# A change to a kernel

A Trainium2 kernel in raw Bass. Each change is traced through the code before it is run; then its result is given, and at the end why.

## The inputs

From the reference program:

~~~python
kernel_name = 'mk_gnn_resnorm_d1_gnn_r32_c59dbb'
_drawn_inputs = setup_inputs
def setup_inputs(seed: int=0):
    np.random.seed(seed)
    _w = jnp.asarray
    def _rec_inputs():
        import jax
        import jax.numpy as jnp
        _gk = jax.random.key(seed)
        x = -0.0003713 + 1 * jax.random.normal(jax.random.fold_in(_gk, 1), (3125, 256), jnp.float32)
        src = jax.random.randint(jax.random.fold_in(_gk, 2), (50000,), 0, 3125, jnp.int32)
        dst = jax.random.randint(jax.random.fold_in(_gk, 3), (50000,), 0, 3125, jnp.int32)
        _o = jnp.argsort(dst, stable=True)
        src = src[_o]
        dst = dst[_o]
        edge_type_8 = jax.random.randint(jax.random.fold_in(_gk, 12), (50000,), 0, 8, jnp.int32)
        return (x, src, dst, edge_type_8)
    x, src, dst, edge_type_8 = _rec_inputs()
    def _L0_gnn_setup():
        import jax, jax.numpy as jnp
        import numpy as np
        N, E = (50000, 25000)
        IN = HID = OUT = 256
        K = 3
        def _gcn_norm(edge_index, num_nodes):
            row, col = (edge_index[0], edge_index[1])
            deg = jax.ops.segment_sum(jnp.ones((edge_index.shape[1],), jnp.float32), col, num_segments=num_nodes)
            dis = jnp.where(deg > 0, jax.lax.rsqrt(jnp.maximum(deg, 1.0)), 0.0)
            return dis[row] * dis[col]
        def _tagconv(x, src, dst, norm, W, b):
            out = x @ W[0]
            h = x
            for k in range(1, K + 1):
                msg = norm[:, None] * h[src]
                h = jax.ops.segment_sum(msg, dst, num_segments=x.shape[0])
                out = out + h @ W[k]
            return out + b
        key = jax.random.key(seed)
        ks = jax.random.split(key, 9)
        s = 0.02
        return {'x': jax.random.normal(ks[0], (N, IN), dtype=jnp.float32), 'edge_index': jax.random.randint(ks[1], (2, E), 0, N, dtype=jnp.int32), 'edge_type': jax.random.randint(ks[2], (E,), 0, 8, dtype=jnp.int32), 'W1': jax.random.normal(ks[3], (K + 1, IN, HID), dtype=jnp.float32) * s, 'b1': jnp.zeros((HID,), dtype=jnp.float32), 'W2': jax.random.normal(ks[4], (K + 1, HID, HID), dtype=jnp.float32) * s, 'b2': jnp.zeros((HID,), dtype=jnp.float32), 'W3': jax.random.normal(ks[5], (K + 1, HID, OUT), dtype=jnp.float32) * s, 'b3': jnp.zeros((OUT,), dtype=jnp.float32)}
    _L0_gnn_all = _L0_gnn_setup()
    _L0_gnn_in = {k: v for k, v in _L0_gnn_all.items() if k in ('W1', 'b1', 'W2', 'b2', 'W3', 'b3')}
    del _L0_gnn_all
    return {'x': x, 'src': src, 'dst': dst, 'edge_type_8': edge_type_8, 'L0_gnn_W1': _L0_gnn_in['W1'], 'L0_gnn_b1': _L0_gnn_in['b1'], 'L0_gnn_W2': _L0_gnn_in['W2'], 'L0_gnn_b2': _L0_gnn_in['b2'], 'L0_gnn_W3': _L0_gnn_in['W3'], 'L0_gnn_b3': _L0_gnn_in['b3']}
def setup_inputs(seed=0):
    import zlib
    import numpy as np
    out = dict(_drawn_inputs(seed))
    spreads = {'L0_gnn_b1': (0.0, 0.544), 'L0_gnn_b2': (0.0, 0.1), 'L0_gnn_b3': (0.0, 0.1)}
    factors = {'L0_gnn_W1': 3.608}
    for name, (base, spread) in spreads.items():
        noise = np.random.default_rng([zlib.crc32(name.encode()), seed]).standard_normal(out[name].shape)
        drawn = base * np.exp(spread * noise) if base else spread * noise
        out[name] = jnp.asarray(drawn.astype(out[name].dtype))
    for name, factor in factors.items():
        out[name] = (out[name] * factor).astype(out[name].dtype)
    return out
~~~

## The kernel

This version passes the check below. Parts that the changes do not touch are left out, as marked.

~~~python
from contextlib import ExitStack
import concourse.bass as bass
from concourse import mybir
P = 128
N = 3125
E = 50000
F = 256
NT = 25
NP = NT * P
TAIL = N - (NT - 1) * P
EVEN = TAIL // 16 * 16
WIN = 128
GRAN = 16
GD = 5
GS = 4
# ... lines 16 to 22 left out
NTB = -(-N // GD) - BT
# ... lines 24 to 26 left out
TC = TAILAT - BT * GD
NQ = 3
QW = 5
QK = -(-BH // P)
HALF = 64
GH = 32
GV = 5
PG = 2
PW = PG * GV
PF = PW - 1
NPAIR = -(-(N - ND) // (PG * GH))
NE = NPAIR * PW
NR = NE + NTB
# ... lines 40 to 46 left out
SGW = 18
# ... lines 48 to 50 left out
HP = 125
# ... lines 52 to 54 left out
QB = 2 * QW + 1
MID = (GD - 1) / 2
VALID = MID * MID + 0.5
KEYS = NT * GD
BV = 8
NB = -(-NW // BV)
NO = 3
CST = 22
SPREAD = 17
RULED = 24
OUTSIDE = 4096.0
LONGER = {2: 5, 5: 10, 8: 15, 12: 20, 15: 25, 18: 30}
# ... lines 67 to 80 stand in the diff
VL = 2
RB = 4
SC = 64.0
SV = 16.0
EPS = 1e-5
XC = (0, 4, 8, 12, 17, 21, 25)
# ... lines 87 to 100 left out
I32 = mybir.dt.int32
# ... lines 102 to 111 left out
def schedule():
    out = [("P", 0, 3, t) for t in range(NT)]
    for L in range(3):
        for k in (2, 1, 0):
            done, at, turned, fresh = [], 0, 0, []
            steps = FIRST if (L, k) == (0, 2) else LONGER if (L, k) in LONG else LAST if (L, k) == (2, 0) else STEPS
            for i, t in enumerate(dense(L, k)):
# ... lines 119 to 123 left out
                    out += [("S", 0, k, tile_of(st)) for st in sequence(L, k)[at:steps.get(i, at)] if st % GV == 0]
                out.append(("P", L, k, t))
                if k == 0 and L < 2:
# ... lines 127 to 129 left out
                    turned = len(done)
# ... lines 131 to 134 left out
                        out.append(("P", L, k, tile_of(s)))
# ... lines 136 to 164 left out
    before = hops[:hops.index((L, k))]
    return NGA * len(before) + PF * sum(hop in LONG for hop in before)
def ring(sched):
    slots, use, before = list(range(NFIRST)), {}, {}
    out = {}
    for L, k, s in (it[1:] for it in sched if it[0] == "G"):
# ... lines 171 to 179 left out
def general_path(nc, x, edges, Ws, bb, vd, out, A8, bank, cst, dg, w, g, lnb, identf, onesf, S, s_msg):
# ... lines 181 to 226 left out
    def deg_pe(e, i, n0):
        e.wait_ge(S["s_lp"], i + n0 + 1)
        e.matmul(DG[:, 0:NT], oh[:, 0:P], oh[:, P:P + NT], start=False, stop=False,
                 skip_group_check=True).then_inc(S["s_ld"], 1)
# ... lines 231 to 244 left out
    def turned(t):
        for c in range(2):
            op("pe", lambda e, c=c: e.transpose(bank[6][:, c * P:(c + 1) * P], gt[:, c * P:(c + 1) * P],
                                                identf[:, :]))
        op("dve", lambda e: e.tensor_copy(gTs[:, :, t * P:(t + 1) * P],
                                          bank[6][:, 0:F].rearrange("p (c m) -> p c m", c=2)))
# ... lines 251 to 262 left out
    for L in range(3):
# ... lines 264 to 270 left out
        for k in (2, 1, 0):
            for q in range(NQ):
# ... lines 273 to 290 left out
                def hop_pe(e, i, n0, ms=s_msg[loops[0] - 1], tiles=tiles, accs=accs):
                    e.wait_ge(S["s_lp"], 2 * i + n0 + n0 - NCH + 2)
                    e.wait_ge(ms, i * 16 + 16)
                    for n, t in enumerate(tiles):
                        mm = e.matmul(accs[t], oh[:, n * P:(n + 1) * P], msg, start=False, stop=False,
                                      skip_group_check=True)
                    mm.then_inc(S["s_ld"], 1)
# ... lines 298 to 358 left out
def groups_of(i):
    last = [-1] + [(P * (j + 1) - 1) // GW for j in range(TD)] + [NG - 1]
    return list(range(last[i] + 1, last[i + 1] + 1)) if i < len(DENSE) else []
def trailing(sched, empty, split):
# ... lines 363 to 366 left out
    def ends():
        return [("V",) + it[1:] for it in waiting]
    for it in sched:
# ... lines 370 to 377 left out
        L, k, t = it[1:]
# ... lines 379 to 405 left out
def bass_tag_gnn_layernorm(nc, x, xt, table, heads, edges, Ws, bs, vd, vh, out):
# ... lines 407 to 411 left out
    for it in SCHED:
# ... lines 413 to 430 left out
    for L, k in HOPS:
# ... lines 432 to 436 left out
    with ExitStack() as ctx:
# ... lines 438 to 444 left out
        AT = sb("AT", [P, NT, TC + HALF], F16)
        V = [sb(f"V{i}", [P, NT, 512], F16) for i in range(2)]
        SG = sb("SG", [P, NE, GH], F8)
        KS = sb("KS", [P, NR], I32)
        KD = sb("KD", [P, NR], F16)
        found = sb("found", [4 * NPAIR, 1], F32)
        less = sb("less", [4 * NPAIR, 1], F32)
        per = sb("per", [NR, 8], F32)
        mid = sb("mid", [NR, 2], F32)
        tk = sb("tk", [P, 5, NTB], F32)
        GB = sb("GB", [P, NSLOT, 512], F16)
# ... lines 456 to 458 left out
        identf = sb("identf", [P, P], F32)
# ... lines 460 to 485 left out
        OB = w1[:, 0:NO * P * BV].rearrange("p (r u j v) -> p r u j v", r=NO, u=BV // VL, v=VL)
        iotaB = w1[:, 3072:3072 + P * VL].rearrange("p (j v) -> p j v", v=VL)
        KKb = w1[:, 3328:3328 + QK * P]
        OK = g2[:, 0:NO * KEYS * BV].rearrange("p (r u j v) -> p r u j v", r=NO, u=BV // VL, v=VL)
        KBb = g2[:, 3008:3008 + QK * P]
        v0 = V[0][:, :, :].rearrange("p a b -> p (a b)")
        g1 = gT[:, :, :, :, :].rearrange("p a b c d -> p (a b c d)")
        gb = GB[:, :, :].rearrange("p a b -> p (a b)")
        U2 = HV // VL
        OH = v0[0:HP, 6400:6400 + HV * HALF].rearrange("p (u j v) -> p u j v", u=U2, v=VL)
        OQ = v0[0:HP, 8192:8192 + HV * QB].rearrange("p (u j v) -> p u j v", u=U2, v=VL)
        OG = v0[0:HP, 8704:8704 + HV * 4 * NPAIR].rearrange("p (u j v) -> p u j v", u=U2, v=VL)
        iotaQ = gb[:, 0:QB * VL].rearrange("p (j v) -> p j v", v=VL)
        iotaG = gb[:, 64:64 + 4 * NPAIR * VL].rearrange("p (j v) -> p j v", v=VL)
        rules = gb[0:1, 2048:2048 + 16 * NR].bitcast(F32).rearrange("p (d r) -> p d r", r=NR)
        ruled = gb[0:8, 5632:5632 + 2 * NR].bitcast(F32)
        place = gb[0:NR, 4096:4096 + 2 * P].bitcast(F32)
# ... lines 503 to 509 stand in the diff
        hpf, hqf, hs = (tf[0:HP, 128 + 16 * i:128 + 16 * i + HV // 2].bitcast(F16) for i in range(3))
        upto = tf[0:HALF, 192:192 + QB]
        keys = (tf, g[:, 0:2, :].rearrange("p a b -> p (a b)"))
        bank = [ps(f"pb{i}", [P, 512], F32) for i in range(8)]
        bank_of, free, user = {}, [0, 1, 2, 5, 6], {}
        for e, (L, k, t) in p_of.items():
            few = (L, k) == (0, 2) or (L, k) == (0, 3) and not 10 <= t < 17
            if (L, k) == (0, 3) and t < len(PAIRED):
                b = PAIRED[t]
            elif (L, k, t) == (0, 2, 0) or k < 3 and t not in dense(L, k):
# ... lines 520 to 536 left out
        TB = bank[3:5]
        CB = bank[3]
        BB = bank[5:7]
# ... lines 540 to 543 left out
        S = {n: sem(n) for n in names}
# ... lines 545 to 547 left out
        s_x = [sem(f"s_x{i}") for i in range(len(XC) - 1)]
        s_ol = [sem(f"s_ol{i}") for i in range(RB)]
        s_msg = [sem(f"s_msg{i}") for i in range(9 * NQ)]
        s_gl = [sem(f"s_gl{i}") for i in range(QW + 1)]
# ... lines 552 to 576 left out
        def _(sp):
# ... lines 578 to 580 left out
            def keep(L, k, n):
# ... lines 582 to 584 left out
                if t < NT - 1:
                    sp.dma_start(vh[b][t * P:t * P + P, :], V[b][:, t, :]).then_inc(s_vd[b], 16)
                    return
                sp.dma_start(vh[b][t * P:t * P + HALF, 0:F], V[b][0:HALF, t, 0:F]).then_inc(s_vd[b], 16)
                sp.dma_start(vh[b][t * P:t * P + HALF, F:512], V[b][HALF:P, t, 0:F]).then_inc(s_vd[b], 16)
# ... lines 590 to 621 left out
            sp.dma_start(ruled, rules).then_inc(S["s_rl"], 16)
# ... lines 623 to 658 left out
        def _(pool):
            iota = dict(channel_multiplier=0, allow_small_or_imprecise_dtypes=True)
            pool.memset(ones16[:, :], 1.0).then_inc(S["s_cst"], 1)
            pool.iota(iotaB, pattern=[[1, P], [0, VL]], base=0, **iota).then_inc(S["s_cst"], 1)
            pool.iota(iotaQ, pattern=[[1, QB], [0, VL]], base=0, **iota).then_inc(S["s_cst"], 1)
            pool.memset(gb[0:HALF, 512:512 + 6 * P].bitcast(F32), 1.0).then_inc(S["s_cst"], 1)
            pool.wait_ge(S["s_cst"], 4)
            pool.affine_select(out=m_low, in_=m_low, compare_op=ALU.is_gt, fill=0.0, base=0,
                               pattern=[[1, P]], channel_multiplier=-1).then_inc(S["s_cst"], 1)
            pool.affine_select(out=m_from, in_=m_from, compare_op=ALU.is_ge, fill=0.0, base=0,
                               pattern=[[-1, P]], channel_multiplier=1).then_inc(S["s_cst"], 1)
            pool.affine_select(out=m_past, in_=m_past, compare_op=ALU.is_gt, fill=0.0, base=-HALF,
                               pattern=[[1, P]], channel_multiplier=-1).then_inc(S["s_cst"], 1)
            pool.wait_ge(S["s_cst"], 5)
            pool.affine_select(out=m_low, in_=m_low, compare_op=ALU.is_ge, fill=0.0, base=HALF,
                               pattern=[[-1, P]], channel_multiplier=1).then_inc(S["s_cst"], 1)
            for j, (step, first) in enumerate(((PG * GH, ND), (PG * GH, ND + PG * GH), (PG * GH, ND + GH),
                                               (GD, BT * GD))):
                pool.iota(iotaG[:, NPAIR * j:NPAIR * (j + 1), :], pattern=[[step, NPAIR], [0, VL]], base=first - JZ,
                          **iota).then_inc(S["s_cst"], 1)
            pool.iota(thr[:, 0, :], pattern=[[GD * P, QW]], base=0, channel_multiplier=GD,
                      allow_small_or_imprecise_dtypes=True).then_inc(S["s_cst"], 1)
            pool.memset(identf[:, :], 0.0).then_inc(S["s_cst"], 1)
            pool.wait_ge(S["s_cst"], 14)
            pool.tensor_scalar(thr[:, 1, :], thr[:, 0, :], MID, 0.0, ALU.add, ALU.add).then_inc(S["s_cst"], 1)
            pool.affine_select(out=identf[:, :], in_=identf[:, :], compare_op=ALU.not_equal, fill=1.0, base=0,
                               pattern=[[-1, P]], channel_multiplier=1).then_inc(S["s_cst"], 1)
            pool.iota(thS[:, :], pattern=[[-2, GD + 1]], base=GD, **iota).then_inc(S["s_cst"], 1)
# ... lines 687 to 693 left out
            pool.memset(onesf[:, :], 1.0).then_inc(S["s_cst"], 1)
# ... lines 695 to 698 left out
            pool.memset(mine, 0.0).then_inc(S["s_pc"], 1)
# ... lines 700 to 714 left out
            pool.iota(rules[:, 3, NE:NR], pattern=[[GD, NTB]], base=BT * GD, **iota).then_inc(S["s_pc"], 1)
# ... lines 716 to 726 left out
            for n, many in enumerate((float(E), 0.0, 17.0, float(E))):
                pool.memset(want[:, n:n + 1], many).then_inc(S["s_cst"], 1)
            steps5 = 0
            def done5(ins):
                nonlocal steps5
                steps5 += 1
                ins.then_inc(S["s_ps5"], 1)
                pool.wait_ge(S["s_ps5"], steps5)
            def factors():
                pool.wait_ge(S["s_dg"], 4)
                pool.wait_ge(S["s_c0"], 1)
                pool.tensor_scalar(cst[:, 1, :], cst[:, 0, :], SC, 0.0, ALU.mult, ALU.add).then_inc(S["s_cs"], 1)
                pool.tensor_scalar(cst[:, 7, :], dg[:, 7, :], 0.5 / SX, 0.0, ALU.mult, ALU.add).then_inc(S["s_sm"], 1)
                pool.tensor_scalar(cst[:, 3, :], dg[:, 5, :], 2.0 / SV, 0.0, ALU.mult, ALU.add).then_inc(S["s_cs"], 1)
                pool.tensor_scalar(cst[:, 4, :], dg[:, 5, :], 2.0 / (SV * SC), 0.0, ALU.mult,
                                   ALU.add).then_inc(S["s_cs"], 1)
                pool.memset(AT[:, :, TC + TAIL:TC + HALF], 0.0).then_inc(S["s_at0"], 1)
            def fetch_edges():
                pool.wait_ge(S["s_cp5"], 2)
# ... lines 746 to 752 stand in the diff
                pool.wait_ge(S["s_pc"], RULED + 1)
                done5(pool.tensor_scalar(mid[:, 1:2], mid[:, 0:1], per[:, 1:2], per[:, 7:8], ALU.mult, ALU.add))
                done5(pool.tensor_scalar(place, place, per[:, 2:3], mid[:, 1:2], ALU.mult, ALU.add))
                done5(pool.tensor_scalar(place, place, -1.0, 0.0, ALU.max, ALU.min))
                done5(pool.tensor_scalar(place, place, OUTSIDE, per[:, 3:4], ALU.mult, ALU.subtract))
# ... lines 758 to 765 stand in the diff
                pool.wait_ge(S["s_a2"], t + 1)
                if t >= RB:
                    pool.wait_ge(S["s_v"], t - RB + 1)
                pool.tensor_scalar(t1[0:r, t % RB, :], V[0][0:r, t, 0:F], SC, 0.0, ALU.mult,
                                   ALU.add).then_inc(S["s_hs64"], 1)
            pool.wait_ge(S["s_dg"], 3)
# ... lines 772 to 791 stand in the diff
                was = None
                for st in (it[3] for it in SCHED if it[:3] == ("G", L, k)):
                    for d, p in fetches(st):
                        slot, _, before = RING[fetched(L, k) + d]
                        if before not in (None, was):
                            name, count = free_of[before]
                            pool.wait_ge(S[name], count)
                        was = before
                        pool.indirect_dma_start(GB[:, slot, :], None, vh[vbuf[(L, k + 1)]][:, :],
# ... lines 801 to 804 left out
        def _(act):
            act.wait_ge(S["s_cst"], 1)
            act.activation(lnb[:, 0, 0:1], ones16[:, 0:1], ACT.Sign)
            act.wait_ge(S["s_w"], 16)
            act.activation(Whl[:, 0, :, 3, 0:F], W3, ACT.Copy, scale=SW).then_inc(S["s_whi"], 1)
            def x_high(c):
# ... lines 811 to 818 stand in the diff
                act.wait_ge(s_xl[u % RB], 16 * (u // RB + 1))
                act.activation(high, xr[:, u % RB, :], ACT.Copy, scale=SV).then_inc(S["s_wi"], 1)
                act.wait_ge(S["s_wi"], 2 * u + 1)
                if u >= 2:
                    act.wait_ge(S["s_wq"], u - 1)
                act.activation(scratch, high, ACT.Copy, scale=SC).then_inc(S["s_wi"], 1)
            def scale_start(k, t):
                act.wait_ge(S["s_pj"], s_no[(0, k, t)] + 1)
                acc = PB[pe_no[(0, k, t)]][:, 0:512 if t < NT - 1 else F]
                act.activation(acc, acc, ACT.Copy, scale=cst[:, 7, t:t + 1]).then_inc(S["s_pm"], 1)
# ... lines 829 to 832 left out
            act.wait_ge(S["s_cst"], 17)
# ... lines 834 to 839 left out
            act.wait_ge(S["s_cst"], 18)
            act.activation(lnb[:, 1, 0:2], onesf[:, :], ACT.Sqrt)
            act.wait_ge(S["s_gc"], 1)
            act.wait_ge(S["s_pc"], 3)
            act.activation(found[:, :], bank[5][0:4 * NPAIR, 0:1], ACT.Relu, bias=less[:, :]).then_inc(S["s_cp5"], 1)
            act.wait_ge(S["s_dg"], 1)
            act.activation(dg[:, 2, :], dg[:, 1, :], ACT.Sqrt).then_inc(S["s_sq"], 1)
            def kept(c):
                act.wait_ge(S["s_kt"], c + 1)
                act.activation(KBb[:, KQ * P * c:KQ * P * (c + 1)], TB[1][:, 0:KQ * P], ACT.Copy).then_inc(S["s_ka"], 1)
            kept(0)
            def columns(gi):
                n = min(GS, NW - gi * GS)
                act.wait_ge(S["s_vis"], gi + 1)
                z, at = (A8, gi * GW) if gi * GW < NC else (AT, gi * GW - NC)
                to = z[:, :, at:at + n * GD]
                act.activation(to.rearrange("p a (g w) -> p a g w", w=GD),
                               BB[gi % 2][:, 0:n * KEYS].rearrange("p (g a w) -> p a g w", a=NT, w=GD),
                               ACT.Copy, saturate=False).then_inc(S["s_ev"], 1)
            def last_rows(i):
                act.wait_ge(S["s_ev"], groups_of(i)[-1] + 1)
                if i == TD:
                    act.wait_ge(S["s_at0"], 1)
                    act.activation(AT[HALF:P, NT - 1, :], AT[0:HALF, NT - 1, :], ACT.Copy,
                                   scale=1.0 / SC).then_inc(S["s_at"], 1)
                    return
                act.activation(A8[HALF:P, NT - 1, i * P:(i + 1) * P], A8[0:HALF, NT - 1, i * P:(i + 1) * P], ACT.Copy,
                               scale=1.0 / SC, saturate=False).then_inc(S["s_at"], 1)
            def scaled(ms):
                act.wait_ge(S["s_nr"], turn(ms[0]) + 1)
                for m in ms:
                    ln = lnb[0:rows(order[(2, 0)][m]), spot(m), :]
                    y = g[0:rows(order[(2, 0)][m]), m % RB, :]
# ... lines 873 to 897 stand in the diff
                    continue
                if it[0] == "B":
                    if it[1] > max(max(gs) for gs in BEHIND_V.values()):
# ... lines 901 to 906 left out
                if it[0] == "T":
# ... lines 908 to 912 left out
                    act.activation(gT[:, t, :, 0, :], TB[j % 2][:, 0:F].rearrange("p (c m) -> p c m", c=2),
                                   ACT.Copy, scale=1.0 / SC).then_inc(S["s_th"], 1)
# ... lines 915 to 917 left out
                if (L, k) == (0, 3):
                    if what == "V":
                        act.wait_ge(S["s_ps"], (t | 1 if t < len(PAIRED) else t) + 1)
# ... lines 921 to 925 left out
                if what == "V":
# ... lines 927 to 935 left out
                    if k == 1 and L < 2 and n < 8:
                        act.wait_ge(S["s_vis"], NG)
                        act.wait_ge(S["s_s5"], 2 + -(-NE // SGW))
# ... lines 939 to 952 left out
                act.activation(t1[0:r, e % RB, :], lo, ACT.Copy, scale=sc).then_inc(S["s_a1"], 1)
                if k == 0 and by_queue(L + 1, t) and L < 2:
                    n = n_of[(L, k, t)]
                    act.wait_ge(S["s_yg"], x_no[(L + 1, t)] + 1)
                    act.activation(split[n % 2][:, :, 0, :], g[:, n % 2, :].rearrange("p (c m) -> p c m", c=2),
                                   ACT.Copy, scale=1.0 / SC).then_inc(S["s_yh"], 1)
# ... lines 959 to 977 left out
        def _(pe):
            def emptied(was):
                if was[1] > 0:
                    pe.wait_ge(S["s_v"], v_no[was] + 1)
# ... lines 982 to 989 stand in the diff
                    pe.wait_ge(S["s_ev"], gi - 1)
                for k in range(min(GS, NW - gi * GS)):
                    vis = GS * gi + k
                    b = vis // BV
                    if k == 0 or vis % BV == 0:
                        pe.wait_ge(S["s_ob"], 2 * b + 2)
                    mm = pe.matmul(BB[gi % 2][:, k * KEYS:(k + 1) * KEYS], OB[:, b % NO, vis % BV // VL, :, vis % VL],
                                   OK[:, b % NO, vis % BV // VL, :, vis % VL], start=(k == 0), stop=True, skip_group_check=True)
                mm.then_inc(S["s_vis"], 1)
            pe.wait_ge(S["s_cst"], 1)
            for i in range(HN):
                pe.wait_ge(S["s_oh"], 2 + (i >= 2 * (U2 // 2)))
                mm = pe.matmul(bank[0][0:HALF, 0:QB], OH[:, i // VL, :, i % VL], OQ[:, i // VL, :, i % VL],
                               start=(i == 0), stop=(i == HN - 1), skip_group_check=True)
            mm.then_inc(S["s_cnt"], 1)
            pe.wait_ge(S["s_cst"], 8)
            pe.wait_ge(S["s_up"], 1)
            for n, (m, a) in enumerate(((m_low, 1), (m_from, 0), (m_past, 2))):
                mm = pe.matmul(bank[7][:, 0:QW], m, upto[:, a:a + 2 * QW - 1:2], start=(n == 0), stop=(n == 2),
                               skip_group_check=True)
            mm.then_inc(S["s_cnt"], 1)
            pe.wait_ge(S["s_og"], 1)
            for i in range(HN):
                mm = pe.matmul(bank[5][0:4 * NPAIR, 0:1], OG[:, i // VL, :, i % VL], ones16[0:HP, 0:1], start=(i == 0),
                               stop=(i == HN - 1), skip_group_check=True)
            mm.then_inc(S["s_gc"], 1)
            def first_projection(t):
                e = pe_no[(0, 3, t)]
                if e in user and t >= len(PAIRED):
                    emptied(p_of[user[e]])
                if bank_of[e] > 4 and t >= len(PAIRED):
                    pe.wait_ge(S["s_ev"], len(groups_of(0)))
                pe.wait_ge(S["s_xd"], next(c for c in range(len(XC)) if t < XC[c]))
                acc = first_acc(t)
                r = P if t < NT - 1 else HALF
                for c in range(2):
                    for half, part in ((0, slice(0, F)), (0, slice(F, 512)), (1, slice(0, F))):
                        mm = pe.matmul(acc, gT[:, t, c, half, 0:r], Whl[:, 0, c, 3, part],
                                       start=(c == 0 and half == 0 and part.start == 0),
                                       stop=(c == 1 and half == 1), skip_group_check=True)
                mm.then_inc(S["s_ps"], 1)
            pe.wait_ge(S["s_wl"], 1)
            for t in range(6):
                first_projection(t)
            pe.wait_ge(S["s_pl5"], 2)
            pe.wait_ge(S["s_dw"], 3)
            for b in range(GD):
                for i in range(GD):
                    at = P * b - i + GD - 1
                    mm = pe.matmul(bank[7][:, b:b + GD * (QW - 1) + 1:GD], places[:, at:at + P], dgh[:, :, i],
                                   start=(b == 0 and i == 0), stop=(i == GD - 1), skip_group_check=True)
# ... lines 1041 to 1069 stand in the diff
                for m in range(2):
                    mm = pe.transpose(TB[1][:, m * P:m * P + NR], wf[0:NR, m * P:(m + 1) * P],
                                      identf[0:NR, 0:NR])
                mm.then_inc(S["s_t5"], 1)
            def tail(L, k, acc):
                t, at = NT - 1, (NT - 1) * P
                hi, lo = acc[0:HALF, 0:F], acc[HALF:P, 0:F]
                for c in range(2):
                    pe.matmul(hi, gT[:, t, c, 0, 0:HALF], Whl[:, L % 2, c, k, 0:F], start=(c == 0),
                              stop=(k == 3 and c == 1), skip_group_check=True)
                    pe.matmul(lo, gT[:, t, c, 0, 0:HALF], Whl[:, L % 2, c, k, F:512], start=(c == 0), stop=False,
                              skip_group_check=True)
                for c in range(2):
                    mm = pe.matmul(lo, gT[:, t, c, 1, 0:HALF], Whl[:, L % 2, c, k, 0:F], start=False,
                                   stop=(k == 3 and c == 1), skip_group_check=True)
                return mm
            def project(L, k, t, acc):
                for c in range(2):
                    pe.matmul(acc[:, :], gT[:, t, c, 0, :], Whl[:, L % 2, c, k, :], start=(c == 0), stop=False,
                              skip_group_check=True)
                    mm = pe.matmul(acc[:, F:512], gT[:, t, c, 1, :], Whl[:, L % 2, c, k, 0:F], start=False,
                                   stop=(k == 3 and c == 1), skip_group_check=True)
                return mm
            def started(k, t):
                e = pe_no[(0, k, t)]
                acc = PB[e]
# ... lines 1096 to 1102 stand in the diff
                r, high, low = (P, acc[:, :], slice(0, 512)) if t < NT - 1 else (HALF, acc[0:HALF, 0:F], slice(0, F))
                for c in range(2):
                    pe.matmul(high, gT[:, t, c, 0, 0:r], Whl[:, 0, c, k, low], start=(c == 0), stop=False,
                              skip_group_check=True)
                    if t == NT - 1:
                        pe.matmul(acc[HALF:P, 0:F], gT[:, t, c, 0, 0:r], Whl[:, 0, c, k, F:512], start=(c == 0),
                                  stop=False, skip_group_check=True)
                for c in range(2):
# ... lines 1111 to 1116 stand in the diff
                acc = bank[7]
                if st % GV == 0 and L == 0:
                    pe.wait_ge(S["s_pm"], s_no[(L, k, t)] + 1)
                elif st % GV == 0:
                    emptied(p_of[user[e]])
# ... lines 1122 to 1125 left out
                for j, (d, p) in enumerate(multiplied(st)):
                    if (L, k) == (0, 2):
                        pe.wait_ge(S["s_s5"], 3 + p // SGW)
                    slot, use, _ = RING[fetched(L, k) + d]
                    pe.wait_ge(s_gb[slot], 16 * use)
                    if t == NT - 1:
                        for m in range(2):
                            at = HALF * m + GH * j
                            mm = pe.matmul(acc[at:at + GH, 0:F], SG[:, p, :], GB[:, slot, F * m:F * (m + 1)],
                                           start=False, stop=last_step(st), skip_group_check=True)
                        continue
                    mm = pe.matmul(acc[GH * j:GH * j + GH, :], SG[:, p, :], GB[:, slot, :], start=False,
                                   stop=last_step(st), skip_group_check=True)
                mm.then_inc(S["s_ps" if last_step(st) else "s_gm"], 1)
            def work(it, within={}):
# ... lines 1141 to 1146 left out
                if it[0] == "T":
# ... lines 1148 to 1154 left out
                    elif j == 1:
                        pe.wait_ge(S["s_s5"], 2)
                    else:
                        pe.wait_ge(S["s_kb"], QK // KQ)
                    for c in range(2):
                        at = 2 + j % 2
                        mm = pe.transpose(TB[j % 2][:, c * P:(c + 1) * P], g[:, at, c * P:(c + 1) * P],
                                          identf[:, :])
                    mm.then_inc(S["s_tp"], 1)
# ... lines 1164 to 1166 left out
                if k < 3 and t not in dense(L, k):
                    reckon(L, k, t)
                    return
                if (L, k) == (0, 3):
# ... lines 1171 to 1178 stand in the diff
                elif e in user:
                    emptied(p_of[user[e]])
                if (L, k, t) == (0, 1, 0):
                    pe.wait_ge(S["s_ev"], NG)
# ... lines 1183 to 1186 left out
                elif k == 3:
                    pe.wait_ge(S["s_tl"], t_no[(L, t)] + 1)
                acc = PB[e]
                if L > 0:
                    mm = tail(L, k, acc) if t == NT - 1 else project(L, k, t, acc)
                if k < 3 and t == NT - 1:
                    src = V[vbuf[(L, k + 1)]]
                    if (L, k) == (0, 1):
                        pe.wait_ge(S["s_at"], len(DENSE))
                    for a in range(NT - 1):
                        for other in within.get(a, ()):
                            work(other)
                        pe.matmul(acc[0:HALF, 0:F], AT[:, a, TC:TC + HALF], src[:, a, 0:F], start=False, stop=False,
                                  skip_group_check=True)
                        pe.matmul(acc[HALF:P, 0:F], AT[:, a, TC:TC + HALF], src[:, a, F:512], start=False,
                                  stop=(a == NT - 2), skip_group_check=True)
                    mm = pe.matmul(acc[0:HALF, 0:F], AT[:, NT - 1, TC:TC + HALF], src[:, NT - 1, 0:F], start=False,
                                   stop=True, skip_group_check=True)
                elif k < 3:
                    src = V[vbuf[(L, k + 1)]]
                    coming = groups_of(t + 1) if (L, k) == (0, 2) else []
                    if (L, k) == (0, 2):
                        pe.wait_ge(S["s_ev"], groups_of(t)[-1] + 1)
# ... lines 1210 to 1215 stand in the diff
                        elif n % 3 == 0 and n // 3 < len(coming):
                            build(coming[n // 3])
                        if t == 0:
                            pe.wait_ge(S["s_v"], v_no[(L, k + 1, a)] + 1)
                        if a < NT - 1:
                            mm = pe.matmul(acc[:, :], A8[:, a, t * P:(t + 1) * P], src[:, a, :], start=False,
                                           stop=(n == NT - 1), skip_group_check=True)
# ... lines 1223 to 1225 left out
                        mm = pe.matmul(acc[:, 0:F], A8[:, a, t * P:(t + 1) * P], src[:, a, 0:F], start=False,
                                       stop=(n == NT - 1), skip_group_check=True)
                mm.then_inc(S["s_ps"], 1)
                reckon(L, k, t)
            def reckon(L, k, t):
                if (L, k, n_of[(L, k, t)]) == (2, 0, 13):
                    pe.wait_ge(S["s_ck"], 1)
                    pe.transpose(CB[0:17, 0:P], chk[:, 0:17], identf[:, :]).then_inc(S["s_pk"], 1)
# ... lines 1234 to 1240 left out
            for it in SCHED:
# ... lines 1242 to 1244 left out
                if k == 3 and it[1] == 0 and t >= AHEAD:
                    within.setdefault(t - AHEAD, []).append(it)
                elif k == 3 and it[1] > 0 and hop_over:
                    within.setdefault(LATER[sum(map(len, within.values()))], []).append(it)
                elif it[0] == "S":
                    place = MID_G if starts else LEAD if it[1:] == (0, 2, DENSE[1]) else MID_D
                    starts.append(it)
                    within.setdefault(place, []).append(it)
# ... lines 1253 to 1265 stand in the diff
            kk = 0
            def link(ins):
                nonlocal kk
                kk += 1
# ... lines 1270 to 1282 left out
            dve.wait_ge(S["s_cst"], 3)
# ... lines 1284 to 1294 left out
            dve.tensor_copy(upto, bank[0][0:HALF, 0:QB]).then_inc(S["s_up"], 1)
            dve.wait_ge(S["s_cnt"], 2)
            dve.tensor_scalar(idx[:, 0:QW], bank[7][:, 0:QW], -1.0, 0.0, ALU.add, ALU.max).then_inc(S["s_idx"], 1)
            dve.wait_ge(S["s_cst"], 12)
# ... lines 1299 to 1340 left out
            def kept(c):
                n = KQ * P
                dve.wait_ge(S["s_kt"], c + 1)
                dve.tensor_scalar(KKb[:, n * c:n * (c + 1)], TB[0][:, 0:n], MID - VALID, None,
                                  ALU.add).then_inc(S["s_kb"], 1)
            dve.wait_ge(S["s_cst"], 15)
# ... lines 1347 to 1371 left out
            dve.tensor_scalar(dg[:, 1, :], bank[7][:, 0:NT], 1.0, None, ALU.max).then_inc(S["s_dg"], 1)
            dve.tensor_copy(dg[:, 0, :], bank[7][:, 0:NT]).then_inc(S["s_dg"], 1)
            dve.wait_ge(S["s_dg"], 1)
            dve.reciprocal(dg[:, 3, :], dg[:, 1, :]).then_inc(S["s_dg"], 1)
# ... lines 1376 to 1385 left out
            dve.reciprocal(dg[:, 5, :], dg[:, 7, :]).then_inc(S["s_dg"], 1)
            kept(0)
            nb = 0
            def onehots(gi):
                nonlocal nb
                while nb < NB and BV * nb <= GS * (gi + 1) - 1:
                    if BV * nb % (KQ * P) == 0:
                        dve.wait_ge(S["s_kb"], BV * nb // (KQ * P) + 1)
                        dve.wait_ge(S["s_ka"], BV * nb // (KQ * P) + 1)
                    if nb >= NO:
                        dve.wait_ge(S["s_vis"], (BV * (nb - NO) + BV - 1) // GS + 1)
                    at = slice(BV * nb, BV * (nb + 1))
                    U = BV // VL
                    kb, kk_ = (z[:, at].rearrange("p (u v) -> p u v", v=VL).unsqueeze(2) for z in (KBb, KKb))
                    dve.tensor_tensor(OB[:, nb % NO], iotaB.unsqueeze(1).broadcast_to([P, U, P, VL]),
                                      kb.broadcast_to([P, U, P, VL]), ALU.is_equal).then_inc(S["s_ob"], 1)
# ... lines 1402 to 1408 stand in the diff
                    dve.wait_ge(S["s_s5"], 2)
                dve.tensor_tensor(SG[:, p0:p1, :], iotaB[:, 0:GH, 0].unsqueeze(1).broadcast_to([P, p1 - p0, GH]),
                                  KD[:, p0:p1].unsqueeze(2).broadcast_to([P, p1 - p0, GH]),
                                  ALU.is_equal, saturate=False).then_inc(S["s_s5"], 1)
# ... lines 1413 to 1419 left out
            def verdict(part):
                if part == 0:
                    verdict_maxima()
                elif part == 1:
# ... lines 1424 to 1454 left out
            def turned():
                dve.wait_ge(S["s_t5"], 1)
                dve.tensor_copy(KS[:, :], TB[1][:, 0:NR]).then_inc(S["s_s5"], 1)
                dve.tensor_copy(KD[:, :], TB[1][:, P:P + NR]).then_inc(S["s_s5"], 1)
            def tail_keys():
                s_, d_ = KS[:, NE:NR], KD[:, NE:NR]
                ai, bi = tk[:, 0, :].bitcast(I32), tk[:, 1, :].bitcast(I32)
                dl, sq, kf = tk[:, 2, :], tk[:, 3, :], tk[:, 4, :]
                dve.wait_ge(S["s_s5"], 2)
                dve.wait_ge(S["s_ka"], QK // KQ)
                dve.wait_ge(S["s_kb"], QK // KQ)
# ... lines 1466 to 1473 left out
            was = None
            for it in trailing([it for it in SCHED if it[0] != "S"], 4, 6):
                if was == ("V", 0, 3, 3):
                    dve.wait_ge(S["s_cs"], 4)
                if was in MARKS:
# ... lines 1479 to 1501 stand in the diff
                    _, L, t = it
                    if by_queue(L, t):
                        continue
                    j = t_no[(L, t)]
                    dve.wait_ge(S["s_th"], j + 1)
                    dve.scalar_tensor_tensor(gT[:, t, :, 1, :], gT[:, t, :, 0, :], -SC,
                                             TB[j % 2][:, 0:F].rearrange("p (c m) -> p c m", c=2),
# ... lines 1509 to 1513 left out
                if (L, k) == (0, 3):
                    if what == "V":
                        r = P if t < NT - 1 else HALF
                        lo = V[0][:, t, F:512] if t < NT - 1 else V[0][HALF:P, t, 0:F]
                        dve.wait_ge(S["s_hs64"], t + 1)
                        if t < len(PAIRED):
# ... lines 1520 to 1657 left out
~~~

## The check

Each version is built for the chip and then run in the instruction-level simulator with its race detector on. The run must end, and the outputs must be finite and agree with the reference within bounds. A version can fail by a data race, a semaphore race, a deadlock, NaN or inf, wrong values, a read of memory that it has not written, or a refusal by the build. The simulator fills memory that was never written with NaN and refuses most reads of bytes that still belong to an earlier tile.

## Change 1, to the kernel above

~~~diff
--- before.py
+++ after.py
@@ -67,14 +67,14 @@
 LAST = {4: 5, 8: 10, 11: 15, 15: 20, 18: 25}
 LAG = 3
 LATER = (0, 2, 5, 9, 10, 15)
-AHEAD = 9
-BEHIND_P = {6: (4, 5), 7: (6,)}
+AHEAD = 10
 KEYED = {("V", 0, 3, 7): 0, ("V", 0, 3, 15): 1}
-BEHIND_V = {3: (0, 1), 5: (2, 3), 6: (4, 5), 7: (6,), 19: (7,), 21: (8,), 23: (9,), 24: (10,)}
+TURNED = 4
+BEHIND_V = {1: (0, 1), 2: (2, 3), 3: (4, 5, 6), 19: (7,), 21: (8,), 23: (9,), 24: (10,)}
 SECOND = 11
-MARKS = {("V", 0, 3, 1): 3, ("V", 0, 3, 3): 5, ("V", 0, 3, 5): 7, ("V", 0, 3, 9): 9, ("V", 0, 3, 18): 11, ("V", 0, 3, 22): 13}
+MARKS = {("V", 0, 3, 0): 7, ("V", 0, 3, 9): 9, ("V", 0, 3, 18): 11, ("V", 0, 3, 22): 13}
 SPLITS = {("V", 0, 3, 8): 3, ("V", 0, 3, 11): 4, ("V", 0, 3, 14): 5}
-PAIRED = (6, 6, 2, 2)
+PAIRED = (0, 0, 1, 1, 2, 2, 3, 3, 4, 4)
 MID_D, MID_G, LEAD = 8, 14, 16
 NW1 = 6
 AQ = (0, 1, 2)
@@ -503,7 +503,8 @@
         mine = gb[0:4 * NPAIR, 4608:4608 + 8 * NR].bitcast(F32).rearrange("p (j r) -> p j r", r=NR)
         places = gb[:, 1344:1344 + GD * P + GD - 1]
         m_low, m_from, m_past = (gb[0:HALF, 512 + 2 * P * i:512 + 2 * P * (i + 1)].bitcast(F32) for i in range(3))
-        G = g1[:, 8960:8960 + 4 * P * (QW + 1)].bitcast(I32).rearrange("p (q s e) -> p q s e", q=QW + 1, s=2)
+        G = g1[:, 8960:8960 + 4 * P * QW].bitcast(I32).rearrange("p (q s e) -> p q s e", q=QW, s=2)
+        GE = gb[0:NR, 6400:6400 + 4 * P].bitcast(I32).rearrange("p (s e) -> p s e", s=2)
         wf, tf = (z[:, :, :].rearrange("p a b -> p (a b)") for z in (w, t1))
         gf = v0[:, 10240:10240 + 2 * P * QW].bitcast(F32)
         hI, hm, hp, hq = (tf[0:HP, 32 * i:32 * i + HV].bitcast(I32) for i in range(4))
@@ -746,7 +747,7 @@
                 done5(pool.tensor_scalar(mid[:, 0:1], per[:, 4:5], float(FULL), per[:, 5:6], ALU.add, ALU.min))
                 done5(pool.tensor_scalar(idx[0:NR, QW:QW + 1], mid[:, 0:1], per[:, 0:1], per[:, 6:7], ALU.mult,
                                          ALU.add))
-                pool.indirect_dma_start(G[0:NR, QW, :, :].rearrange("p s e -> p (s e)"), None, table[:, :],
+                pool.indirect_dma_start(GE.rearrange("p s e -> p (s e)"), None, table[:, :],
                                         bass.IndirectOffsetOnAxis(ap=idx[0:NR, QW:QW + 1], axis=0))\
                     .then_inc(s_gl[QW], 16)
             def place_edges():
@@ -758,8 +759,8 @@
             def pass_edges():
                 pool.wait_ge(S["s_ki"], 1)
                 pool.wait_ge(s_gl[QW], 16)
-                pool.tensor_copy(wf[0:NR, 0:P], G[0:NR, QW, 0, :]).then_inc(S["s_k5"], 1)
-                done5(pool.tensor_copy(wf[0:NR, P:2 * P], G[0:NR, QW, 1, :]))
+                pool.tensor_copy(wf[0:NR, 0:P], GE[:, 0, :]).then_inc(S["s_k5"], 1)
+                done5(pool.tensor_copy(wf[0:NR, P:2 * P], GE[:, 1, :]))
                 pool.tensor_tensor(wf[0:NR, P:2 * P], wf[0:NR, P:2 * P], place, ALU.add).then_inc(S["s_k5"], 1)
             def enlarged(t):
                 r = P if t < NT - 1 else HALF
@@ -772,20 +773,14 @@
             done5(pool.tensor_scalar(dg[:, 4, :], dg[:, 0, :], 1.0, 0.0, ALU.min, ALU.add))
             pool.tensor_tensor(cst[:, 0, :], dg[:, 3, :], dg[:, 4, :], ALU.mult).then_inc(S["s_c0"], 1)
             pool.wait_ge(S["s_kt"], 1)
-            for t in range(RB):
+            for t in range(2):
                 enlarged(t)
             factors()
-            for t in range(RB, 6):
+            for t in range(2, NT):
                 enlarged(t)
             fetch_edges()
-            for t in range(6, 9):
-                enlarged(t)
             place_edges()
-            for t in range(9, 12):
-                enlarged(t)
             pass_edges()
-            for t in range(12, NT):
-                enlarged(t)
             pool.wait_ge(S["s_s5"], 2)
             for h, (L, k) in enumerate(HOPS):
                 pool.wait_ge(s_vd[vbuf[(L, k + 1)]], 16 * (NT + 1) * (h // 2 + 1))
@@ -811,8 +806,6 @@
                 act.wait_ge(s_x[c], 16)
                 if XC[c + 1] > 17:
                     act.wait_ge(S["s_ki"], QK // KQ)
-                if XC[c + 1] > 21:
-                    act.wait_ge(S["s_k5"], 2)
                 high, xs = x_part(c, 0)
                 act.activation(high, xs, ACT.Copy, scale=SX).then_inc(S["s_xh"], 1)
             def w_high(u, high, scratch):
@@ -873,25 +866,24 @@
                     act.activation(y, y, ACT.Identity, scale=ln[:, 9:10], bias=ln[:, 10:11]).then_inc(S["s_o"], 1)
             was = None
             for it in trailing(SCHED, 0, 2):
-                if was == ("V", 0, 3, 3):
+                if KEYED.get(was) == 1:
                     act.wait_ge(S["s_gc"], 2)
-                    act.activation(per[:, :], bank[7][0:NR, 0:8], ACT.Copy).then_inc(S["s_cp5"], 1)
-                if KEYED.get(was) == 1:
                     kept(1)
+                    act.activation(per[:, :], TB[1][0:NR, 2 * F - 8:2 * F], ACT.Copy).then_inc(S["s_cp5"], 1)
                 if was and was[:3] == ("V", 0, 3):
+                    if was[3] == 3:
+                        act.wait_ge(S["s_sm"], 1)
+                        scale_start(2, 0)
                     for gi in BEHIND_V.get(was[3], ()):
                         columns(gi)
                         if gi == groups_of(0)[-1]:
                             last_rows(0)
-                if was == ("V", 0, 3, 3):
+                if was == ("V", 0, 3, 4):
                     act.wait_ge(S["s_cs"], 4)
                     act.wait_ge(S["s_sm"], 1)
                     act.activation(cst[HALF:P, 7, NT - 1:NT], cst[0:HALF, 7, NT - 1:NT], ACT.Copy).then_inc(S["s_sm"], 1)
                 if was in SPLITS:
                     x_high(SPLITS[was])
-                if was == ("V", 0, 3, 7):
-                    act.wait_ge(S["s_sm"], 2)
-                    scale_start(2, 0)
                 was = it
                 if it[0] == "S":
                     scale_start(*it[2:])
@@ -982,8 +974,8 @@
                 else:
                     pe.wait_ge(S["s_d1"], pe_no[was] - NT + 1)
             def build(gi):
-                if gi == 1:
-                    emptied((0, 3, 1))
+                if gi == 0:
+                    pe.wait_ge(S["s_cp5"], 1)
                 if gi == len(groups_of(0)):
                     emptied(p_of[last_init])
                 if gi >= 2:
@@ -1041,29 +1033,22 @@
             mm.then_inc(S["s_deg"], 1)
             def selected():
                 pe.wait_ge(S["s_rl"], 16)
-                pe.wait_ge(S["s_dg"], 2)
-                pe.matmul(bank[7][0:NR, 0:8], ruled, identf[0:8, 0:8], start=True, stop=False, skip_group_check=True)
+                pe.matmul(TB[1][0:NR, 2 * F - 8:2 * F], ruled, identf[0:8, 0:8], start=True, stop=False, skip_group_check=True)
                 pe.wait_ge(S["s_pc"], RULED)
                 pe.wait_ge(S["s_cp5"], 1)
                 for j in range(4):
-                    mm = pe.matmul(bank[7][0:NR, 4 + j:5 + j], mine[:, j, :], found[:, :], start=False, stop=(j == 3),
+                    mm = pe.matmul(TB[1][0:NR, 2 * F - 4 + j:2 * F - 3 + j], mine[:, j, :], found[:, :], start=False, stop=(j == 3),
                                    skip_group_check=True)
                 mm.then_inc(S["s_gc"], 1)
             def swapped(c):
                 pe.wait_ge(S["s_ki"], c + 1)
                 if c > 0:
-                    pe.wait_ge(S["s_kb"], c)
-                    pe.wait_ge(S["s_ka"], c)
+                    emptied((0, 3, len(PAIRED) - 1))
                 for m in range(2):
                     for q in range(KQ):
                         at = KQ * P * m + P * q
                         mm = pe.transpose(TB[m][:, q * P:(q + 1) * P], keys[c][:, at:at + P], identf[:, :])
                 mm.then_inc(S["s_kt"], 1)
-            pe.wait_ge(S["s_cst"], 16)
-            swapped(0)
-            selected()
-            for gi in range(4):
-                build(gi)
             def turned():
                 pe.wait_ge(S["s_k5"], 2)
                 pe.wait_ge(S["s_ka"], QK // KQ)
@@ -1096,7 +1081,7 @@
                 if e in user:
                     emptied(p_of[user[e]])
                 if t == 0:
-                    pe.wait_ge(S["s_cp5"], 2)
+                    pe.wait_ge(S["s_dg"], 2)
                     pe.wait_ge(S["s_wq"], 6 - 2 * k)
                     if k < 2:
                         pe.wait_ge(S["s_ev"], NG)
@@ -1111,6 +1096,20 @@
                     mm = pe.matmul(acc[0:r, 0:F], gT[:, t, c, 1, 0:r], Whl[:, 0, c, k, 0:F], start=False, stop=False,
                                    skip_group_check=True)
                 mm.then_inc(S["s_pj"], 1)
+            pe.wait_ge(S["s_cst"], 16)
+            swapped(0)
+            for gi in range(len(groups_of(0))):
+                build(gi)
+                if gi == 0:
+                    pe.wait_ge(S["s_kb"], 1)
+                    first_projection(6)
+                if gi == 1:
+                    started(2, 0)
+                if gi == 3:
+                    first_projection(7)
+            pe.wait_ge(S["s_ka"], 1)
+            for t in (8, 9):
+                first_projection(t)
             def gather(L, k, st):
                 t = tile_of(st)
                 e = pe_no[(L, k, t)]
@@ -1171,8 +1170,7 @@
                     first_projection(t)
                     if t == 15:
                         swapped(1)
-                    if t == NT - 2:
-                        turned()
+                        selected()
                     return
                 if L == 0:
                     pe.wait_ge(S["s_pm"], s_no[(L, k, t)] + 1)
@@ -1210,6 +1208,8 @@
                     for n, a in enumerate(order[(L, k + 1)] if t == 0 else range(NT)):
                         for other in within.get(n, ()):
                             work(other)
+                        if (L, k, t, n) == (0, 2, 1, TURNED):
+                            turned()
                         if (L, k, t) == (0, 2, 0):
                             for gi in coming[(n - SECOND) // 2:(n - SECOND) // 2 + 1] if n >= SECOND and (n - SECOND) % 2 == 0 else ():
                                 build(gi)
@@ -1253,13 +1253,8 @@
                 elif it[0] == "P" and (starts or (k, t) == (2, 0)):
                     work(it, within)
                     within, starts = {}, []
-                elif it[:3] != ("P", 0, 3) or t >= 6:
+                elif it[:3] != ("P", 0, 3) or t >= len(PAIRED):
                     work(it)
-                if it[:3] == ("P", 0, 3):
-                    for gi in BEHIND_P.get(t, ()):
-                        build(gi)
-                    if t == 7:
-                        started(2, 0)
             ending(pe, "pe", told(pe))
         @block.vector
         def _(dve):
@@ -1402,7 +1397,7 @@
                     dve.tensor_tensor(OK[:, nb % NO], iotaB[:, 0:KEYS, :].unsqueeze(1).broadcast_to([P, U, KEYS, VL]),
                                       kk_.broadcast_to([P, U, KEYS, VL]), ALU.is_equal).then_inc(S["s_ob"], 1)
                     nb += 1
-            onehots((BV - 1) // GS)
+            onehots(5)
             def chosen(c):
                 p0, p1 = SGW * c, min(SGW * c + SGW, NE)
                 if c == 0:
@@ -1479,23 +1474,23 @@
                     onehots(MARKS[was])
                 if was in SPLITS:
                     x_low(SPLITS[was])
-                if was == ("V", 0, 3, 5):
+                if was == ("V", 0, 3, 2):
                     x_low(2)
                 if was in KEYED:
                     if KEYED[was] == 0:
                         keyed(1, 1)
                     else:
                         kept(1)
-                if was == ("V", 0, 3, NT - 3):
-                    turned()
                 was = it
                 if it[0] == "B":
                     onehots(it[1])
                     continue
                 if it[0] == "A":
-                    if SGW * it[1] < NE:
-                        chosen(it[1])
-                    if it[1] == 2:
+                    if it[1] == 1:
+                        turned()
+                    if it[1] > 0 and SGW * (it[1] - 1) < NE:
+                        chosen(it[1] - 1)
+                    if it[1] == 3:
                         tail_keys()
                     continue
                 if it[0] == "T":
~~~

### Trace

1. Hunks in diff order.
 - Constants: `AHEAD` 9→10, `BEHIND_P` gone, `TURNED = 4` new, `BEHIND_V` and `MARKS` earlier, `PAIRED` now ten tiles in banks 0,0,1,1,2,2,3,3,4,4.
 - `G` loses its sixth entry; `GE` is new at `gb[0:NR, 6400:6912]`.
 - Pool: `fetch_edges` and `pass_edges` use `GE`; `factors()` runs after two tiles; the edge work runs after all 25 `enlarged`.
 - ACT: `x_high` loses its `s_k5` wait; `per` is read from `TB[1]` columns 504 to 511 after `kept(1)`; `scale_start(2, 0)` moves to V3; the `cst` tail copy moves to V4.
 - PE: `build(0)` waits `s_cp5`; `selected` moves to bank 4 after `swapped(1)`; `turned` moves into (0,2,1); `started(2,0)` waits `s_dg` 2; a new opening order.
 - DVE: `onehots(5)` at first; `x_low(2)` at V2; `turned()` at item A1, with `chosen` shifted by one.

2. Bank 5 and bank 6 under `build`. Bank 5 held the group counts, read by ACT into `found` with `s_cp5` 1; `build(0)` now has `pe.wait_ge(S["s_cp5"], 1)`. Bank 6 has no paired tile any more, so the dropped `emptied((0, 3, 1))` had nothing left to guard there.

3. Banks 3 and 4 are `TB`. `swapped(0)` writes them; DVE `kept(0)` reads bank 3 (`s_kb`), ACT `kept(0)` reads bank 4 (`s_ka`). Could tile 6 overwrite the keys? `pe.wait_ge(S["s_kb"], 1)` stands before `first_projection(6)`, and `pe.wait_ge(S["s_ka"], 1)` before tiles 8 and 9. Both are ordered. Banks 0 to 2 take tiles 0 to 5; bank 0's count was copied before `s_up`, which PE has already waited for.

4. Two tiles in a bank: the second tile's start clears bits of the first. The Trainium skill's PSUM page says only bits are cleared, not data, and the first group is finished. A PE write beside an ACT read in one bank is a collision by that page; ACT waits `(t | 1 if t < len(PAIRED) else t) + 1`, so for t=8 it waits for 10 projections. DVE's matching branch `if t < len(PAIRED):` has its body left out.

5. Opening cycle by hand. PE: build 0, tile 6, build 1, `started(2,0)`, build 2, build 3 (needs `s_ev` 2), tile 7, build 4 (3), build 5 (4), build 6 (5). ACT: V0, V1 (`s_ps` 2, given by tiles 0 and 1), columns 0 and 1; V2 (`s_ps` 4), columns 2 and 3; V3, `scale_start(2,0)`, columns 4 to 6. Every `s_ev` count comes from a column group whose build is already issued: build 6 needs columns(4), which needs build 4. No cycle appears.

6. One-hots. `onehots(5)`: 8·nb ≤ 23 gives nb 0, 1, 2, filling NO=3 slots without a wait on `s_vis`. `MARKS` V0: 7 gives nb=3, waiting `s_vis` (0+7)//4+1 = 2, builds 0 and 1, which need no DVE tile beyond what tile 6 needs. Build 6 starts at vis 24, b=3, `s_ob` 8, supplied there. V9 gives nb=4, `s_vis` 4; V18 nb=5, `s_vis` 6; V22 nb=6, `s_vis` 8, which is build 7 at n=11 of (0,2,0). Tile 22 comes at n=12, so V22 finds build 7 issued.

7. Does `started(2,0)` wait on something that now comes later? It needs `s_dg` 2 (both reads of degrees in bank 7, printed before the DVE loop) and `s_wq` 2. The writer of `s_wq` is left out, so its position is not judged. The old `s_cp5` 2 wait protected `selected` in bank 7; `selected` has left bank 7, so its removal is consistent. Had that wait stayed it would have blocked, since `s_cp5` 2 now comes after V15.

8. `scale_start(2,0)` needs `s_sm` 1 from `factors()`, which follows `enlarged(0)` and `enlarged(1)`, needing `s_a2` 2. ACT is at V3 by then, so it can come. Its scale is column 0 of `cst[:, 7]`, not the tail column. The dropped `s_sm` 2 wait leaves the tail copy at V4 read by a later `scale_start` on ACT itself. Is that ordered? ACT's later `s_ev` 8 is awaited by build 9, whose `s_vis` 10 ACT awaits in columns(9), well ahead of tile 24's start on the printed schedule. ACT is strict FIFO by the tensor page's queue note, so the copy is long finished.

9. `swapped(1)` at t=15, n=5: `emptied((0, 3, 9))` covers the last tile in banks 3 and 4. It needs `s_ki` 2 from `keyed(1, 1)` after DVE V7, available. `selected` then writes columns 504 to 511 of bank 4; keys fill 0 to 255, as `keys[1]` is 512 wide for two halves. The `start=True` clears only bits; the four adds at 508+j follow the first matmul's bits. Would ACT's `kept(1)` read collide with `selected`? ACT first has `act.wait_ge(S["s_gc"], 2)`, raised by `selected`'s last matmul. Ordered.

10. `per` is read after `kept(1)` raised `s_ka` 2, so could `turned` write bank 4 during that read? `turned` also waits `s_k5` 2, raised in `pass_edges`, after `fetch_edges`' `s_cp5` 2, which the `per` copy itself raises. That closes it.

11. `GE`. The indirect DMA writes it; `pool.wait_ge(s_gl[QW], 16)` precedes both copies. Printed neighbours: `mine` ends at 4608+8·NR, `ruled` at 5632+2·NR; with NR ≤ 128 both end below 6400. Later gathers into `GB` follow on Pool after `done5` and `s_s5` 2. NSLOT is left out. The removed `s_k5` wait in `x_high` guarded `g1` 11520 to 12032, inside tiles 22 and 23; nothing is fetched there now, and the rest of `G` is covered by the kept `s_ki` wait.

12. Projections. Tiles 0 to 9 are issued once in the opening; `t >= AHEAD` goes into (0,2,0) at n=t-10, ending at n=14; `t >= len(PAIRED)` skips exactly 0 to 9. Tiles 8 and 9 need `s_xd` 3, raised by `x_low(2)` after V2, with nothing in V2 depending on them.

13. Late edges: Pool runs 25 `enlarged`, then fetch, place and pass; none of these feeds a V of (0,3). PE `turned` at n=4 of (0,2,1), DVE `turned()` at A1. `chosen(it[1] - 1)` keeps order 0, 1, 2 before `tail_keys`, so `3 + p // SGW` still matches. The number and position of A items, and other users of `w` while `wf` waits, lie in left-out lines.

14. Weighing: every printed wait has a producer that is not behind it. The riskiest new access is `selected` and `per` in bank 4, closed by ACT's wait on `s_gc` 2 and PE's on `s_k5` 2. Residual risk is a hang around A1 or a clash over `w`. The forecast is that it passes.

Verdict before the run: it passes the check (chance of passing: 66 in 100).

### Result

The version passed the check.

## Why change 1 passed

A near version failed with a data race:

~~~text
PsumBankConflict: PSUM bank conflict (core 0): Activation READ(pb4) and the earlier PE WRITE(pb4) both use PSUM bank 4, partitions 0-31, and nothing orders them: the earlier instruction is PE instruction #220 and engine Activation is only synchronized with PE instructions through #219.
Prior Instruction I-7338 :  PE Matmult wait:S[s_rl]>=16 out=[dt.float32@pb4_set+504:[[512, 121], [1, 8]]] in=[dt.float32@identf_set:[[128, 8], [1, 8]], dt.float32@GB_set+2816:[[6144, 8], [1, 121]]] start_tensor_calc=True stop_tensor_calc=False tile_size=(32, 128) tile_position=(0, 0) 
[cut]
~~~

From that version to this one:

~~~diff
--- before.py
+++ after.py
@@ -868,6 +868,6 @@
             for it in trailing(SCHED, 0, 2):
                 if KEYED.get(was) == 1:
+                    act.wait_ge(S["s_gc"], 2)
                     kept(1)
-                    act.wait_ge(S["s_gc"], 2)
                     act.activation(per[:, :], TB[1][0:NR, 2 * F - 8:2 * F], ACT.Copy).then_inc(S["s_cp5"], 1)
                 if was and was[:3] == ("V", 0, 3):
~~~

The riskiest place is PSUM bank 4. `selected` now writes columns 504 to 511 of `TB[1]`, right behind the key transposes of `swapped(1)`, whose columns `kept(1)` reads from that bank. `kept(1)` itself waits only for `s_kt` 2, raised by the last transpose, so the first `selected` matmul could run beside the read.

What keeps it right is `act.wait_ge(S["s_gc"], 2)` placed before `kept(1)`: the last matmul of `selected` raises that count, so both Activation reads come after every PE write of `swapped(1)` and `selected`.

The near version had the same wait after `kept(1)`. Its message names an Activation read of pb4 against PE instruction #220, the matmul at `pb4_set+504` with `wait:S[s_rl]>=16`, with Activation synchronized only through #219. That read is likely the one in `kept(1)`.

The rule comes from the message and from the Trainium skill's PSUM page: two engines on one bank and quadrant must be ordered, even at disjoint columns.

The other end also holds. `swapped(1)` first calls `emptied((0, 3, len(PAIRED) - 1))`. PE's `turned` overwrites bank 4 only after `s_k5` 2, which follows Pool's wait on `s_cp5` 2, raised by the `per` copy. The wait makes no cycle, because `selected` needs nothing from `kept(1)`. The page calls such a collision a hardware error; the near version on a chip was not run.

The trace in hindsight. The forecast was right. Step 9 decided it: it asked whether the read in `kept(1)` meets `selected` and closed on the wait for `s_gc` 2, the very line the near version had misplaced; step 10 closed the later overwrite.



Steps 4, 7 and 13 said themselves that DVE's paired branch, the writer of `s_wq` and the A items are left out. Step 8's "ACT is at V3 by then" rests on an unseen raiser of `s_a2`, and step 9's "covers the last tile" on an unseen raiser of `s_v`, for which `emptied` waits. The pass settles, in the simulator, the doubts about a hang around A1 and a clash over `w`.

To carry over. When a small result moves into a PSUM bank that another engine is still reading for an earlier purpose, check that each read of the bank either waits for the newly added writes or is waited for by them, even where the columns are disjoint.
